# A change to a kernel

A Trainium2 kernel in raw Bass. Each change is traced through the code before it is run; then its result is given, and at the end why.

## The inputs

From the reference program:

~~~python
kernel_name = 'mk_conv_attn_hybrid_d4_conv_nhwc768_r4_392624'
~~~

The reference program's inputs, by name, type and shape:

~~~text
x: float32 [8, 32, 32, 192]
L0_conv_Wqkv: float32 [192, 576]
L0_conv_bqkv: float32 [576]
L0_conv_Wproj: float32 [192, 192]
L0_conv_bproj: float32 [192]
L0_conv_rel_pos_h: float32 [64, 16]
L0_conv_rel_pos_w: float32 [64, 16]
L1_conv_qkv_w: float32 [144, 48]
L1_conv_proj_w: float32 [192, 192]
L1_conv_proj_b: float32 [192]
L2_attn_w_qkv: float32 [192, 576]
L2_attn_w_proj: float32 [192, 192]
L2_attn_b_proj: float32 [192]
L2_ffn_Wd: float32 [16, 192]
L2_ffn_Wg: float32 [4, 16]
L2_ffn_We: float32 [4, 16, 16]
L2_ffn_be: float32 [4, 16]
L2_ffn_Wu: float32 [192, 16]
L2_ffn_gamma: float32 [192]
L3_attn_Wq: float32 [192, 192]
L3_attn_Wk: float32 [192, 192]
L3_attn_Wv: float32 [192, 192]
L3_attn_Wp: float32 [192, 192]
L3_attn_bp: float32 [192]
L3_attn_tvk: float32 [30, 16]
L3_attn_thk: float32 [30, 16]
L3_attn_tvv: float32 [30, 16]
L3_attn_thv: float32 [30, 16]
L3_ffn_gate_w: float32 [192, 6]
L3_ffn_gate_b: float32 [6]
L3_ffn_w1: float32 [6, 192, 768]
L3_ffn_b1: float32 [6, 768]
L3_ffn_w2: float32 [6, 768, 192]
L3_ffn_b2: float32 [6, 192]
~~~

## The kernel

This version passes the check below. Parts that the changes do not touch are left out, as marked.

~~~python
from contextlib import ExitStack
import numpy as np
import concourse.bass as bass
from concourse import mybir
F32 = mybir.dt.float32
BF16 = mybir.dt.bfloat16
U32, I32 = mybir.dt.uint32, mybir.dt.int32
ALU = mybir.AluOpType
ACT = mybir.ActivationFunctionType
AX = mybir.AxisListType.X
B, HW, C = 8, 1024, 192
NH, D = 12, 16
P = 128
T = HW // P
G, CG = 2, 96
HEADS = B * NH
# ... lines 17 to 25 left out
    def sb(self, name, shape, dt=F32):
        return self.ctx.enter_context(self.nc.sbuf_tensor(f"{self.name}_{name}", shape, dt))
# ... lines 28 to 42 left out
class Norm:
    def __init__(self, st, kind, eps, X, ident, gavg, J, bank, filled, emptied, rows=CG, early=False):
        self.early = early
        self.kind, self.eps, self.X, self.ident, self.gavg = kind, eps, X, ident, gavg
        self.J, self.bank, self.filled, self.emptied = J, bank, filled, emptied
        self.tok = st.sb("tok", [P, T, C])
        self.xnT = st.sb("xnT", [rows, G, HW])
# ... lines 50 to 159 left out
def project_flat(nc, X, flat, cst, Wqkv):
    J, NB = 4 + 2 * T, 6
    COLS = ((0, 2 * C), (2 * C, 3 * C))
    with Stage(nc, "flat") as st:
# ... lines 164 to 168 left out
        norm = Norm(st, "gn", GN_EPS, X, cst["ident"], cst["gavg"], J, bank, filled, emptied, rows=CG + 1)
        w = st.sb("w", [CG + 1, G, 3 * C])
        rows = [st.sb(f"rows{i}", [P, 4, 3 * C]) for i in range(2)]
        s_w = st.sem("weights_loaded")
        s_ones = st.sem("ones_ready")
        s_st = [st.sem(f"rows{i}_stored") for i in range(2)]
        block = st.block()
        @block.sync
        def _(sp):
            sp.dma_start(w[:, :, :], Wqkv).then_inc(s_w, 16)
            with sp.Fori(0, B) as b:
                for i in range(2):
                    for e in range(2):
                        sp.wait_ge(emptied[e], J // 2 * b + 2 + 4 * (i + 1))
                    for c in range(3):
                        sp.dma_start(flat[c, b, 512 * i:512 * i + 512, :].rearrange("(t p) c -> p t c", p=P),
                                     rows[i][:, :, c * C:(c + 1) * C]).then_inc(s_st[i], 16)
# ... lines 186 to 206 left out
        def empty(eng, which, copy, b):
            for t in range(T):
                n = 4 + 2 * t + which
                c0, c1 = COLS[which]
                if t % 4 == 0:
                    eng.wait_ge(s_st[t // 4], 48 * b)
                eng.wait_ge(filled, J * b + n + 1)
                copy(rows[t // 4][:, t % 4, c0:c1], bank(n)[:, 0:c1 - c0]).then_inc(emptied[which], 1)
# ... lines 215 to 245 left out
def rel_pieces(kind, axis, f, bank, stage, w):
    rows = 3 * w
    if kind == "L0" and axis == 0:
        return [(stage[0:rows, 512 * f:512 * f + 512], bank[0:rows, 0:512])]
    if kind == "L0":
        dst = stage[0:rows, :].rearrange("p (a c) -> p c a", a=32)[:, 16 * f:16 * f + 16, :]
        return [(dst, bank[0:rows, 0:512].rearrange("p (c a) -> p c a", c=16))]
    if axis == 0:
        n0, n1 = ((0, 342), (342, 683), (683, 1024))[f]
        return [(stage[0:rows, n0:n1], bank[0:rows, 0:n1 - n0])]
    c0, c1 = ((0, 11), (11, 21), (21, 31))[f]
    dst = stage[0:rows, 1:HW].rearrange("p (a c) -> p c a", a=33)[:, c0:c1, :]
    out = [(dst, bank[0:rows, 0:33 * (c1 - c0)].rearrange("p (c a) -> p c a", c=c1 - c0))]
    if f == 0:
        out.append((stage[0:rows, 0:1], bank[0:rows, 363:364]))
# ... lines 261 to 281 left out
def relative_terms(nc, kind, scr, w):
# ... lines 283 to 291 left out
    J, NB, NU = len(jobs), 8, 2
    with Stage(nc, f"{kind}R") as st:
# ... lines 294 to 309 left out
        def _(sp):
            def load(u, gr):
                for g in range(G):
                    for i in range(NI):
                        sp.dma_start(qT[u][:, g * NI + i, :],
                                     scr["q"][bass.ds((gr * NI + i) * NH + 6 * g, 6), :, :].rearrange("h r n -> (h r) n")).then_inc(s_q[u], 16)
# ... lines 316 to 340 left out
        def _(pool):
            first, rows, cols = (0, 32, 32) if kind == "L0" else (1, 33, 31)
            for gr in range(B // NI):
# ... lines 344 to 348 left out
                nc.gpsimd.tensor_copy(qC[u][:, :, first:HW].rearrange("p g (c a) -> p g c a", c=cols),
                                      qT[u][:, :, first:HW].rearrange("p g (a c) -> p g c a", a=rows)).then_inc(s_qc, 1)
# ... lines 351 to 374 left out
        def empty(eng, which):
            with eng.Fori(0, B // NI // NU) as i:
                for u in range(NU):
                    gr = i * NU + u
                    for n, (h, ax, j, _, _, pieces) in enumerate(jobs):
                        if n % 2 != which:
                            continue
                        if j < 2:
                            eng.wait_ge(s_out[ax], 16 * PIECES * NG * (2 * gr + h))
                        eng.wait_ge(filled, J * gr + n + 1)
# ... lines 385 to 406 left out
def project_heads(nc, kind, X, VH, scr, cst, w):
# ... lines 408 to 411 left out
    with Stage(nc, f"{kind}A") as st:
# ... lines 413 to 421 left out
        else:
            qk = [st.sb(n, [P, NH, T, D]) for n in ("q_rows", "k_rows")]
# ... lines 424 to 429 left out
        firstv = st.sb("firstv", [1, 2, D])
# ... lines 431 to 438 left out
        def _(sp):
# ... lines 440 to 449 left out
            def load_rows(b):
                for c in range(3):
                    src = scr["flat"][c, b, :, :].rearrange("t (c d) -> (t c) d", d=D)
                    dst = qk[c][:, :, :, :] if c < 2 else VH[:, bass.ds(b * NH, NH), :, :]
                    sp.dma_start(dst.rearrange("p j t d -> p (j t) d"),
                                 src.rearrange("(j p) d -> p j d", p=P)).then_inc(s_rows[c] if c < 2 else s_v, 16)
            def store(b):
                for n, dst, src in ((NK, scr["q"], qT), (NV, scr["k"], kT)):
# ... lines 458 to 463 left out
                    for g in range(G):
                        sp.dma_start(dst[bass.ds(b * NH + 6 * g, 6), :, :].rearrange("h r n -> (h r) n"),
# ... lines 466 to 514 left out
        def empty(eng, which, b, last):
            def copy(dst, src):
                return nc.scalar.copy(dst, src) if which == 0 else nc.vector.tensor_copy(dst, src)
            if kind == "L0":
                eng.wait_ge(s_rows[which], 16 * (b + 1))
                eng.wait_ge(filled, J * b)
                copy(qs[which][:, :, :].rearrange("p t (j d) -> p j t d", j=NH), qk[which][:, :, :, :]).then_inc(s_tok[which], 1)
            for n in range(NQ + which, J, 2):
                if kind == "L3" and not last:
                    if which == 1 and n == NQ + 1:
                        norm.dve_stats(nc, eng, b + 1)
                    if which == 0 and n == NQ + 4:
                        norm.act_std(nc, eng, b + 1)
                    if which == 1 and n == NQ + 5:
                        norm.dve_tok(nc, eng, b + 1, J * b + 4)
                eng.wait_ge(filled, J * b + n + 1)
                if n < NV:
                    isk, g, f = n >= NK, n % 4 // 2, n % 2
                    if n < NQ + 2:
                        eng.wait_ge(s_qk_out, 64 * b)
# ... lines 535 to 541 left out
                else:
                    t = n - NV
                    copy(VH[:, bass.ds(b * NH, NH), t, :], bank(n)[:, 0:C].rearrange("p (h d) -> p h d", h=NH)).then_inc(emptied[which], 1)
                if kind == "L3" and which == 1 and n == NV - 1:
                    eng.wait_ge(emptied[0], J // 2 * b + NV // 2)
                    eng.wait_ge(emptied[1], J // 2 * b + NV // 2)
                    nc.vector.tensor_scalar(kT[:, :, 0:1], kT[:, :, 0:1], first[:, 0:1], first[:, 1:2],
                                            ALU.add, ALU.add).then_inc(s_first, 1)
                if kind == "L3" and which == 1 and n == NV + 1:
                    eng.wait_ge(emptied[0], J // 2 * b + NV // 2 + 1)
                    v0 = VH[0:1, bass.ds(b * NH, NH), 0, :]
                    nc.vector.tensor_tensor(v0, v0, bc(firstv[:, 0, :], 1, NH), ALU.add).then_inc(s_fv, 1)
                    eng.wait_ge(s_fv, 2 * b + 1)
                    nc.vector.tensor_tensor(v0, v0, bc(firstv[:, 1, :], 1, NH), ALU.add).then_inc(s_fv, 1)
# ... lines 556 to 567 left out
        @block.vector
        def _(dve):
            dve.wait_ge(s_w, nw[0])
            def image(b, last):
                if kind == "L3":
                    norm.dve(nc, dve, b)
                empty(dve, 1, b, last)
            if kind == "L3":
                norm.dve_stats(nc, dve, 0)
                norm.dve_tok(nc, dve, 0)
# ... lines 578 to 584 stand in the diff
        TERMS = [((0, 1, 0, 32), (32, 0, own, 16)) for own in (16, 0)]
    else:
        TERMS = [((0, 1, 0, 16), (16, 1, 16, 15), (31, 0, 16, 1), (32, 0, own, 16)) for own in (0, 17)]
# ... lines 588 to 596 stand in the diff
        RAW = [st.sb(f"raw{i}", [P, HW]) for i in range(2)]
        KQ = [st.sb(f"kq{i}", [P, 2, P]) for i in range(2)]
# ... lines 599 to 605 stand in the diff
        ON = [st.sb(f"ON{f}", [P, 8, D] if L0 else [P, 4, 64]) for f in range(2)]
        OT = [st.sb(f"OT{f}", [P, HQ]) for f in range(2)]
        gather = st.sb("gather", [P, TW])
        MR = st.sb("max_rows", [T, P], BF16)
        R = st.ps("R", [P, 2 * NR, HQ])
        O = st.ps("O", [P, 2, 512])
        s_c = st.sem("constants_loaded")
        s_one = st.sem("ones_set")
        s_oh = st.sem("marks_copied")
        s_ld = [st.sem(f"head_loaded{i}") for i in range(2)]
# ... lines 616 to 619 left out
        s_va = st.sem("values_ready")
# ... lines 621 to 629 left out
        s_exp = st.sem("probs_ready")
        s_pv = st.sem("batch_summed")
        s_ot = st.sem("sums_copied")
        s_tr = st.sem("sums_transposed")
        s_pew = st.sem("tensor_wait_passed")
        s_dn = st.sem("reciprocal_ready")
        s_on = st.sem("unit_normalised")
        s_po = [st.sem(f"sums_stored{f}") for f in range(2)]
        s_re = st.sem("image_piece_reordered")
        block = st.block()
# ... lines 640 to 646 stand in the diff
            with eng.Fori(1, last) as i:
                for u in range(n):
# ... lines 649 to 655 stand in the diff
        def score_pair(u, j):
            p = (u + 2 * j) % NR
            return R[:, 2 * p:2 * p + 2, :]
        def max_pair(u, j):
            p = (u + 2 * j + 1) % NR
            return R[:, 2 * p:2 * p + 2, :]
        def max_tile(H, u, i, j):
# ... lines 663 to 674 stand in the diff
                pos(sp, s_kq, 4 * (H - 1))
                sp.sem_inc(s_spw, 1)
                pos(sp, s_tq, 4 * (H - 1))
                sp.sem_inc(s_spw, 1)
                raw, kq, h3 = RAW[u % 2], KQ[u % 2], u % 3
                sp.dma_start(kq[:, 0, :], scr["k"][H, :, :].rearrange("d (c n) -> (d c) n", n=P)).then_inc(s_ld[u % 2], 16)
                sp.dma_start(kq[:, 1, :], scr["q"][H, :, :].rearrange("d (c n) -> (d c) n", n=P)).then_inc(s_ld[u % 2], 16)
                i3 = i * (NS // 3) + u // 3
                for h in range(2):
                    for dst, ax, first, n in TERMS[h]:
                        sp.dma_start(raw[HALF[h] + dst:HALF[h] + dst + n, :],
                                     scr[f"rel{ax}"][i3, 3 * first + h3:3 * (first + n - 1) + h3 + 1:3, :]).then_inc(s_ld[u % 2], 16)
                    sp.dma_start(raw[HALF[h] + QH:HALF[h] + 64, :], scr["q"][H, :, :]).then_inc(s_ld[u % 2], 16)
            def store_parts(H, u):
# ... lines 689 to 692 left out
                parts, pk = scr["parts"][u % NU, :, :, :].rearrange("b d (c n) -> (d c) b n", n=P), PK[u % 2]
                sp.dma_start(parts[:, 3:6, :], pk[:, 0:5:2, :]).then_inc(s_pks, 16)
                sp.dma_start(parts[:, 1:3, :], pk[:, 1:4:2, :]).then_inc(s_pks, 16)
                sp.dma_start(parts[:, 0:7:6, :], pk[:, 1:3, :]).then_inc(s_pks, 16)
            def place(H, u):
# ... lines 698 to 702 left out
                for h in range(2):
                    keys = slice(HQ * h, HQ * h + HQ)
                    sp.dma_start(KS[u % NU][HALF[h] + QH:HALF[h] + 64, 0, :], parts[3 * D:4 * D, keys]).then_inc(s_kd, 16)
                    sp.dma_start(KS[u % NU][HALF[h]:HALF[h] + QH, 1, :], parts[4 * D:7 * D, keys]).then_inc(s_kd, 16)
                    sp.dma_start(QS[u % NU][HALF[h]:HALF[h] + QH, 3, :], parts[0:3 * D, :]).then_inc(s_kd, 16)
            def row(H, u):
# ... lines 709 to 715 left out
                for h in range(2):
                    sp.dma_start(QS[u % NU][HALF[h] + QH:HALF[h] + MH, 3, :], scr["max"]).then_inc(s_mr, 16)
            def store_sums(H, u):
                for f in range(UNITS):
                    sp.wait_ge(s_on, UNITS * H + f + 1)
                    sp.sem_inc(s_spw, 1)
                    o = u % 2 if L0 else f
                    rows = scr[f"sums{kind}"][H, :, :] if L0 else scr[f"sums{kind}"][H, HQ * f:HQ * f + HQ, :]
                    sp.dma_start(rows.rearrange("(q p) d -> p q d", p=P), ON[o][:, :, :]).then_inc(s_po[o], 16)
            def reorder(b, j):
                src = scr["sumsL0"][bass.ds(b * NH, NH), :, :].rearrange("h n d -> (h n) d").rearrange("(m j) d -> j m d", j=NH)
                dst = scr["tokens"][b, :, :].rearrange("t (c d) -> (t c) d", d=D).rearrange("(j m) d -> j m d", j=NH)
                sp.dma_start(dst[j, :, :], src[j, :, :]).then_inc(s_re, 16)
            load(0, 0, 0)
            load(1, 1, 0)
            for n in range(3):
                store_parts(n, n)
                place(n, n)
                load(n + 2, n + 2, 0)
# ... lines 735 to 747 stand in the diff
                    store_sums(H - 1, u - 1)
                if L0 and u >= 1 and (not isinstance(i, int) or i >= 1):
                    if u == 1:
                        for f in range(2):
                            sp.wait_ge(s_po[f], 16 * NH // 2 * i)
# ... lines 753 to 762 stand in the diff
            if L0:
                for j in range(NH):
                    reorder(B - 1, j)
                sp.wait_ge(s_re, 16 * HEADS)
        @block.gpsimd
        def _(pool):
# ... lines 769 to 775 stand in the diff
            def prepare(H, u, i):
                def step(ins, s, n):
# ... lines 778 to 784 stand in the diff
                pool.sem_inc(s_passed, 1)
                step(nc.gpsimd.tensor_copy(pk[:, 0:2, :], kq[:, :, :]), s_kq, 1)
                step(nc.gpsimd.tensor_tensor(kq[:, :, :], kq[:, :, :], pk[:, 0:2, :], ALU.subtract), s_kq, 2)
                step(nc.gpsimd.tensor_copy(pk[:, 2:4, :], kq[:, :, :]), s_kq, 3)
                nc.gpsimd.tensor_tensor(pk[:, 4, :], kq[:, 0, :], pk[:, 2, :], ALU.subtract).then_inc(s_kq, 1)
                pos(pool, s_st, 8 * (H - NU + 1))
                pool.sem_inc(s_passed, 1)
                step(nc.gpsimd.tensor_copy(q[:, 0, :], raw[:, :]), s_tq, 1)
                step(nc.gpsimd.tensor_tensor(raw[:, :], raw[:, :], q[:, 0, :], ALU.subtract), s_tq, 2)
# ... lines 794 to 802 stand in the diff
                values(n, n)
            def steps(H, u, i):
                nxt = ahead(H, u, i, 3)
                if nxt is not None:
                    prepare(*nxt)
                nxt = ahead(H, u, i, 2)
                if nxt is not None:
                    values(nxt[0], nxt[1])
            groups(pool, steps)
        @block.tensor
        def _(pe):
            pe.wait_ge(s_oh, 1)
            pe.wait_ge(s_one, 1)
            def max_scores(pair, H, u, t):
                if t == 0:
                    pe.wait_ge(s_kd, 96 * (H + 1))
# ... lines 819 to 825 stand in the diff
                pair = score_pair(u, j)
# ... lines 827 to 834 stand in the diff
                pos(pe, s_mc, H)
# ... lines 836 to 853 stand in the diff
                pe.wait_ge(s_ot, g + 1)
                pe.sem_inc(s_pew, 1)
                for q in range(4):
                    mm = nc.tensor.matmul(O[:, bank, q * TW:(q + 1) * TW], OT[bank][:, q * P:(q + 1) * P], gather[:, :],
                                          start=True, stop=True)
                mm.then_inc(s_tr, 1)
            for n in range(14):
                pos(pe, s_mx, n - 2)
                p = n % NR
                max_scores(R[:, 2 * p:2 * p + 2, :], n // T, n // T, n % T)
# ... lines 864 to 866 left out
            def steps(H, u, i):
                started = not isinstance(H, int) or H >= 1
                for j in range(8):
                    if j == 0:
                        pe.wait_ge(s_mr, 32 * (H + 1))
                    if isinstance(H, int) and 8 * H + j + 12 >= T * HEADS:
                        pe.wait_ge(s_exp, 8 * H + j - 2)
                    else:
                        pe.wait_ge(s_mx, 8 * H + j + 13)
                    if L0:
                        scores(u, j, j // 2, j % 2)
                    else:
                        scores(u, j, j % 4, j // 4)
                    tile = max_tile(H, u, i, j)
# ... lines 881 to 890 stand in the diff
                            bank = u % 2 if L0 else 0
                            pos(pe, s_on, H - 1 if L0 else 2 * H - 1)
                            max_rows(nxt[0], nxt[1], bank)
                    if j == 3 and started:
                        if L0:
                            turn(H - 1, (u - 1) % 2)
                        else:
                            turn(2 * H - 1, 1)
# ... lines 899 to 906 stand in the diff
            def copy_sums(g, bank, done):
                act.wait_ge(s_pv, done)
                pos(act, s_tr, g - 1)
                nc.scalar.copy(OT[bank][:, :], O[:, bank, :]).then_inc(s_ot, 1)
# ... lines 911 to 924 stand in the diff
                dve.wait_ge(s_mf, T * H + t + 1)
                nc.vector.tensor_reduce(nmax[:, u % 2, t:t + 1], pair.rearrange("p j n -> p (j n)"), AX, ALU.max,
                                        negate=True).then_inc(s_mx, 1)
            def copy_rows(H, bank):
                dve.wait_ge(s_mt, H + 1)
                pos(dve, s_mo, 16 * H)
                nc.vector.tensor_copy(MR[:, :], O[0:T, bank, 0:P]).then_inc(s_mc, 1)
            def normalise(g, H, u, f):
                bank = u % 2 if L0 else f
                dve.wait_ge(s_tr, g + 1)
                if L0:
                    o = O[:, bank, 0:4 * TW].rearrange("p (q f w) -> p f q w", q=4, f=2)
                    den = rden[:, bank, :].rearrange("p (f q) -> p f q", f=2)
                    nc.vector.reciprocal(den, o[:, :, :, D]).then_inc(s_dn, 1)
                    dve.wait_ge(s_dn, g + 1)
                    pos(dve, s_po[bank], 16 * (H // 2) if isinstance(H, int) else 8 * (H - u % 2))
                    nc.vector.tensor_tensor(ON[bank][:, :, :].rearrange("p (f q) d -> p f q d", f=2), o[:, :, :, 0:D],
                                            den.to_broadcast([P, 2, 4, D]), ALU.mult).then_inc(s_on, 1)
                    return
                o = O[:, bank, 0:4 * TW].rearrange("p (q w) -> p q w", q=4)
                den = rden[:, bank, 0:4]
                nc.vector.reciprocal(den, o[:, :, D]).then_inc(s_dn, 1)
                dve.wait_ge(s_dn, g + 1)
                pos(dve, s_po[bank], 16 * H)
                nc.vector.tensor_tensor(ON[bank][:, :, :], o[:, :, D + 1:TW], den.to_broadcast([P, 4, 64]), ALU.mult)
                nc.vector.tensor_tensor(VH[:, H, 4 * f:4 * f + 4, :], o[:, :, 0:D], den.to_broadcast([P, 4, D]),
                                        ALU.mult).then_inc(s_on, 1)
            for n in range(14):
                p = n % NR
                take_max(R[:, 2 * p:2 * p + 2, :], n // T, n // T, n % T)
                if n == T - 1:
                    copy_rows(0, 0)
            def steps(H, u, i):
                for j in range(8):
                    tile = max_tile(H, u, i, j)
                    if tile is not None:
                        take_max(max_pair(u, j), tile[0], tile[1], tile[3])
                    if j == 2:
                        nxt = ahead(H, u, i, 1)
# ... lines 964 to 974 stand in the diff
        ring = st.ps("ring", [P, NB, 512])
        a = [st.sb(f"a{i}", [P, T, C]) for i in range(2)]
        aT = st.sb("aT", [CG, G, HW])
        wp = st.sb("wp", [CG, G, C])
        bias = st.sb("bias", [P, C])
        dram = source[0] == "dram"
        s_w = st.sem("weights_loaded")
        s_a = [st.sem(f"source_ready{i}") for i in range(2)]
        filled = st.sem("bank_filled")
        s_tr = [st.sem("transposed_scalar"), st.sem("transposed_vector")]
# ... lines 985 to 1034 left out
        def _(act):
            with act.Fori(0, B // 2) as i:
                for u in range(2):
                    b = i * 2 + u
                    if not dram:
                        act.wait_ge(filled, J * b)
                        nc.scalar.copy(a[u][:, :, :].rearrange("p t (h d) -> p h t d", h=NH),
                                       source[1][:, bass.ds(b * NH, NH), :, :]).then_inc(s_a[u], 1)
# ... lines 1043 to 1056 left out
def project_dilated(nc, X, planes, cst, Wqkv):
    MT = 3
    J, NB = 4 + 2 * MT * 2, 6
    with Stage(nc, "L1A") as st:
# ... lines 1061 to 1092 left out
        def empty(eng, which, copy, b):
            eng.wait_ge(s_st, 32 * MT * b)
            for m in range(2 * MT):
                n = 4 + 2 * m + which
                eng.wait_ge(filled, J * b + n + 1)
# ... lines 1098 to 1108 left out
def attend_dilated(nc, planes, y, cst):
    NSET, KK, PL, R3 = 3, 9, 8, 3
    PAD = 3
    S = 32 + 2 * PAD
    N, U2 = 12, 24
    HQ = 512
    ROWS = 16
    GR = 32 * R3
    with Stage(nc, "L1B") as st:
        Q = [st.sb(f"Q{i}", [P, HW]) for i in range(NSET)]
        raw = [[st.sb(f"raw{c}{i}", [P, HW]) for c in range(2)] for i in range(2)]
        Kp = [st.sb(f"K{i}", [P, S, S]) for i in range(NSET)]
        Vp = [st.sb(f"V{i}", [P, S, S]) for i in range(NSET)]
        prod = [st.sb(f"qk{i}", [P, R3, HQ]) for i in range(2)]
        part = [st.sb(f"av{i}", [P, R3, HQ]) for i in range(2)]
        acc = [st.sb(f"av_sum{i}", [P, R3, HQ]) for i in range(2)]
        Ssb = [st.sb(f"scores{i}", [GR, 4, P]) for i in range(2)]
        E_ = [st.sb(f"E{i}", [P, 4, KK, PL]) for i in range(2)]
        AT = [st.sb(f"AT{i}", [GR, HQ]) for i in range(2)]
        Ysb = [st.sb(f"ysum{i}", [P, 4, P]) for i in range(2)]
        yst = [st.sb(f"y{i}", [P, PL, 4, D]) for i in range(2)]
# ... lines 1130 to 1134 left out
        S_ = st.ps("S", [P, HQ])
# ... lines 1136 to 1140 left out
        s_c = st.sem("constants_loaded")
# ... lines 1142 to 1149 left out
        s_exp = st.sem("probs_ready")
# ... lines 1151 to 1162 left out
        def pos(eng, s, v):
            if v > 0:
                eng.wait_ge(s, v)
# ... lines 1166 to 1173 left out
        def _(sp):
            for dst, src in ((planesum[:, :, :], cst["planesum"]), (close[:, :], cst["close"]), (spread[:, :, :], cst["spread"])):
                sp.dma_start(dst, src).then_inc(s_c, 16)
            def load(n):
                pos(sp, s_cp, n - 1)
                pos(sp, s_prod, 6 * (n - NSET + 1))
                for c, dst in enumerate((Q[n % NSET], raw[n % 2][0], raw[n % 2][1])):
                    sp.dma_start(dst[:, :], planes[n * 384 + c * P:n * 384 + (c + 1) * P, :]).then_inc(s_ld[n % NSET], 16)
            def store(U):
                sp.wait_ge(s_y, U + 1)
                sp.dma_start(y[U // 2 * PL:(U // 2 + 1) * PL, HQ * (U % 2):HQ * (U % 2 + 1), :].rearrange("l (p t) d -> p l (t d)", t=4),
# ... lines 1185 to 1187 left out
            for U in range(U2):
                if U % 2 == 0 and U // 2 + 2 < N:
# ... lines 1190 to 1197 left out
        def _(pool):
            for U in range(U2):
# ... lines 1200 to 1202 left out
                for j in range(R3):
                    m = R3 * U + j
                    pos(pool, s_sc, m - 1)
                    q = Q[n % NSET][:, HQ * hf:HQ * hf + HQ].rearrange("p (y x) -> p y x", x=32)
# ... lines 1207 to 1209 left out
        def _(pe):
            pe.wait_ge(s_c, 48)
# ... lines 1212 to 1227 left out
            def turn_probs(U):
                pe.wait_ge(s_exp, U + 1)
# ... lines 1230 to 1286 left out
        def _(act):
            act.wait_ge(s_z, 1)
            def pad(n):
# ... lines 1290 to 1292 left out
                nc.scalar.copy(Kp[n % NSET][:, PAD:PAD + 32, PAD:PAD + 32], raw[n % 2][0][:, :].rearrange("c (y x) -> c y x", y=32))
                nc.scalar.copy(Vp[n % NSET][:, PAD:PAD + 32, PAD:PAD + 32],
                               raw[n % 2][1][:, :].rearrange("c (y x) -> c y x", y=32)).then_inc(s_cp, 1)
# ... lines 1296 to 1299 left out
            def exp(U):
                act.wait_ge(s_sub, U + 1)
                nc.scalar.activation(E_[U % 2][:, :, :, :], E_[U % 2][:, :, :, :], ACT.Exp, scale=float(D) ** -0.5).then_inc(s_exp, 1)
# ... lines 1303 to 1307 left out
            def copy_sums(U):
                act.wait_ge(s_id, U + 1)
                pos(act, s_ty, U - 1)
                nc.scalar.copy(Ysb[U % 2][:, :, :], Y[:, :].rearrange("k (p t) -> k t p", t=4)).then_inc(s_ye, 1)
# ... lines 1312 to 1317 left out
            for U in range(U2):
                if U % 2 == 0 and U // 2 + 2 < N:
# ... lines 1320 to 1322 left out
                if U >= 1:
                    copy_sums(U - 1)
# ... lines 1325 to 1328 left out
            copy_sums(U2 - 1)
        @block.vector
        def _(dve):
# ... lines 1332 to 1347 left out
            def denominators(U):
                dve.wait_ge(s_exp, U + 1)
                step(nc.vector.tensor_reduce(sm[U % 3][:, :, :], E_[U % 2][:, :, :, :].rearrange("p t k l -> p t l k"), AX, ALU.add))
                step(nc.vector.reciprocal(sm[U % 3][:, :, :], sm[U % 3][:, :, :]))
            def weigh(U, j):
# ... lines 1353 to 1356 left out
                dst = acc[U % 2] if j == 0 else part[j - 1]
                nc.vector.tensor_tensor(image(dst[:, :, :]), image(Wp[:, :, :]), neighbours(Vp[n % NSET], n, hf, j),
                                        ALU.mult).then_inc(s_av, 1)
            def add(U, j):
# ... lines 1361 to 1364 left out
                i = nc.vector.tensor_tensor(a, a, part[j - 1][:, :, :], ALU.add)
# ... lines 1366 to 1370 left out
            def normalise(U):
                dve.wait_ge(s_ty, U + 1)
                pos(dve, s_out[U % 2], 16 * (U // 2))
                nc.vector.tensor_tensor(yst[U % 2][:, :, :, :].rearrange("p l t d -> p t l d"),
                                        YT[:, :].rearrange("p (t l d) -> p t l d", t=4, l=PL),
                                        sm[U % 3][:, :, :].to_broadcast([P, 4, PL, D]), ALU.mult).then_inc(s_y, 1)
            shift(0)
            denominators(0)
            for U in range(U2):
# ... lines 1380 to 1388 left out
                if U >= 1:
                    normalise(U - 1)
            normalise(U2 - 1)
LM = 16
NGRP = B * G
def landmark_scores(nc, X, QT, BKall, K2, T3, cst, w):
    J, NB = 4 + 8 + T, 4
    with Stage(nc, "L2A") as st:
# ... lines 1397 to 1511 left out
        def empty(eng, which, b, last):
            for n in range(4 + which, J, 2):
                if not last:
                    if n == 5:
                        norm.dve_stats(nc, eng, b + 1)
                    if n == 8:
                        norm.act_std(nc, eng, b + 1)
                    if n == 9:
                        norm.dve_tok(nc, eng, b + 1, J * b + 4)
                eng.wait_ge(filled, J * b + n + 1)
                if n < 12:
                    g, f = n % 4 // 2, n % 2
                    if n < 6:
                        eng.wait_ge(s_pass, 2 * b)
                    dst, src, sc = (qT if n < 8 else kT)[:, g, f * 512:(f + 1) * 512], bank(n)[0:CG, :], 0.25 if n < 8 else 1.0
                else:
                    if n < 14:
                        eng.wait_ge(s_pool, 2 * b)
# ... lines 1530 to 1704 left out
def landmark_outputs(nc, X, QT, BKall, M2, cst, Wp):
    J = 20
    with Stage(nc, "L2C") as st:
# ... lines 1708 to 1720 left out
        s_exp = st.sem("probs_ready")
# ... lines 1722 to 1771 left out
        def _(act):
            with act.Fori(0, B) as b:
                act.wait_ge(filled, J * b)
                nc.scalar.copy(q2[:, :, :], QT[:, bass.ds(b * G, G), :]).then_inc(s_tr[0], 1)
                for n in range(4):
                    act.wait_ge(s_sub, 4 * b + n + 1)
                    nc.scalar.activation(E_[:, n, :], E_[:, n, :], ACT.Exp).then_inc(s_exp, 1)
# ... lines 1779 to 1782 left out
        def _(dve):
            with dve.Fori(0, B) as b:
# ... lines 1785 to 1791 left out
                for n in range(4):
                    dve.wait_ge(s_exp, 4 * b + n + 1)
# ... lines 1794 to 1952 left out
def relative_outputs(nc, X, VH, scr, cst, w):
    W = (33, 31)
    TR = 4
    M = 3 * D
# ... lines 1957 to 1965 left out
    with Stage(nc, "L3C") as st:
# ... lines 1967 to 1970 left out
        PR = st.sb("sums", [P, NH, T, 64])
        PI = st.sb("sums_by_triple", [P, TR, T, 64 * 3])
        vs = st.sb("pv", [P, T, C])
# ... lines 1974 to 1987 left out
        def _(sp):
# ... lines 1989 to 1991 left out
            with sp.Fori(0, B) as b:
                sp.wait_ge(s_pi, TR * b)
                sp.sem_inc(s_sp, 1)
                for h in range(NH):
                    sp.dma_start(PR[:, h, :, :], scr["sumsL3"][b * NH + h, :, :].rearrange("(t p) r -> p t r", p=P)).then_inc(s_ld, 16)
        @block.gpsimd
        def _(pool):
            pool.wait_ge(s_w, 64)
            with pool.Fori(0, B) as b:
# ... lines 2001 to 2004 left out
                pool.wait_ge(s_ld, 16 * NH * (b + 1))
# ... lines 2006 to 2056 left out
        def _(act):
            with act.Fori(0, B) as b:
                act.wait_ge(filled, J * b)
                nc.scalar.copy(vs[:, :, :].rearrange("p t (h d) -> p h t d", h=NH), VH[:, bass.ds(b * NH, NH), :, :]).then_inc(s_vs, 1)
                for tr in range(TR):
                    for j in range(6):
# ... lines 2063 to 2066 left out
                        rows = (99, 99, 93, 93, M, M)[j]
                        dst = (ST[j // 2][tr % 2][:, j % 2 * 512:(j % 2 + 1) * 512] if j < 4
                               else oT[:, tr, (j - 4) * 512:(j - 3) * 512])
                        nc.scalar.copy(dst, ring[0:rows, n % NB, :]).then_inc(emptied[0], 1)
        @block.vector
        def _(dve):
            with dve.Fori(0, B) as b:
                for tr in range(TR):
                    dve.wait_ge(emptied[0], NA * b + 6 * tr + 6)
                    for r, (ax, _, f) in enumerate(rel):
# ... lines 2077 to 2080 left out
                        pieces = rel_pieces("L3", ax, f, ring[:, n % NB, :], oT[:, tr, :], D)
# ... lines 2082 to 2094 left out
def experts(nc, X, cst, w, scr):
# ... lines 2096 to 2106 left out
    with Stage(nc, "L3F") as st:
        H = st.ps("H", [P, 4, 512])
# ... lines 2109 to 2123 left out
        before = st.sb("before", [32, 33])
        thr, upto, iota = st.sb("thresholds", [P, 16]), st.sb("upto", [P, NE, NE]), st.sb("iota", [P, max(NT)])
        S, oh1, oh2, M, V, tmp = (st.sb(n, [P, MAXT, NE]) for n in ("S", "first", "second", "both", "slots", "chosen"))
# ... lines 2127 to 2166 left out
        def pos(eng, s, v):
            if v > 0:
                eng.wait_ge(s, v)
# ... lines 2170 to 2172 left out
        def _(sp):
# ... lines 2174 to 2178 left out
            for g in range(NG):
                dst = scr[f"rows{g}"].rearrange("(p r) c -> p (r c)", p=P)
# ... lines 2181 to 2183 left out
            def load_rows(i):
# ... lines 2185 to 2188 left out
                src = scr[f"rows{g}"][TILE * (i - FIRST[g]):TILE * (i - FIRST[g] + 1), :].rearrange("(p h) c -> p h c", h=2)
# ... lines 2190 to 2214 left out
        def _(pool):
            nc.gpsimd.memset(ones[:, :], 1.0)
            nc.gpsimd.memset(hm[0][:, :, :], 0.0).then_inc(s_set, 1)
            for g, (b0, n) in enumerate(ROUTES):
                pool.wait_ge(s_rt, g + 1)
                pool.wait_ge(s_zf[g], 16 * -(-2 * NT[g] // ROWS))
                for t in range(b0 * T, (b0 + n) * T):
                    for k in range(2):
                        nc.gpsimd.indirect_dma_start(scr[f"rows{g}"], bass.IndirectOffsetOnAxis(POS[k][:, t:t + 1], 0),
# ... lines 2224 to 2233 left out
        def _(pe):
# ... lines 2235 to 2268 left out
            def turn(i):
                pe.wait_ge(s_xl[i % NB], 32 * (i // NB + 1))
                pos(pe, s_xt, i)
                for part in range(2):
                    for h in range(2):
                        mm = nc.tensor.transpose(TRP[:, part * TILE + h * P:part * TILE + (h + 1) * P],
                                                 xg[i % NB][:, h, part * P:(part + 1) * P], cst["ident"][:, :])
                mm.then_inc(s_tr, 1)
            def hidden(i):
# ... lines 2278 to 2284 left out
                for m in range(FM // 2):
                    for half in range(2):
                        rows, o = slice(64 * half, 64 * half + 64), m + 3 * half
                        mm = nc.tensor.matmul(H[:, HB[o], HC[o]:HC[o] + TILE], wb[rows, W1B + m * P:W1B + (m + 1) * P], xt[rows, 1, :],
# ... lines 2289 to 2352 left out
        def _(dve):
# ... lines 2354 to 2369 left out
            def normalise(b):
                dve.wait_ge(s_std, b + 1)
                step(VE.reciprocal(rstd[b % 2][:, :], rstd[b % 2][:, :]))
                for t in range(T):
                    i = VE.tensor_scalar(XN[:, b * T + t, :], X[:, b * T + t, :], mv[b % 2][:, t, 0:1], rstd[b % 2][:, t:t + 1],
                                         ALU.subtract, ALU.mult)
                i.then_inc(s_tok, 1)
# ... lines 2377 to 2434 left out
            normalise(0)
            for b in range(B):
                if b + 2 < B:
                    stats(b + 2)
                if b + 1 < B:
                    normalise(b + 1)
# ... lines 2441 to 2468 left out
def build(nc, w, out):
    with ExitStack() as ctx:
        X = ctx.enter_context(nc.sbuf_tensor("X", [P, B * T, C], F32))
# ... lines 2472 to 2489 left out
        def part(prefix):
            return {k[len(prefix):]: v for k, v in w.items() if k.startswith(prefix)}
        scr = {"q": dram("scr_q", [HEADS, D, HW]), "k": dram("scr_k", [HEADS, D, HW]),
               "rel0": dram("scr_rel0", [HEADS // 3, 99, HW]), "rel1": dram("scr_rel1", [HEADS // 3, 96, HW])}
        scr["max"] = nc.dram_tensor("scr_max", [1, HW], BF16, kind="Internal").ap()
        scr["parts"] = nc.dram_tensor("scr_parts", [NBUF, 7, D, HW], BF16, kind="Internal").ap()
        scr["sumsL0"] = dram("scr_sumsL0", [HEADS, HW, D])
        scr["flat"] = dram("scr_flat", [3, B, HW, C])
        scr["tokens"] = dram("scr_tokens", [B, HW, C])
        with nc.sbuf_tensor("VH0", [P, HEADS, T, D], F32) as VH:
            project_flat(nc, X, scr["flat"], cst, w["L0_Wqkv"])
            project_heads(nc, "L0", X, VH, scr, cst, part("L0_"))
            relative_terms(nc, "L0", scr, part("L0_"))
            attend(nc, "L0", VH, scr, cst)
        project_out(nc, "L0C", X, ("dram", scr["tokens"]), w["L0_Wproj"], w["L0_bproj"], cst)
        planes, y = dram("scr_planes", [B * 4 * 144, HW]), dram("scr_y", [96, HW, D])
# ... lines 2506 to 2509 left out
        with ExitStack() as held:
            QT = held.enter_context(nc.sbuf_tensor("L2_QT", [CG, NGRP, HW], F32))
            BK, K2, T3, M2 = (held.enter_context(nc.sbuf_tensor(f"L2_{n}", [CG, NGRP, CG], F32)) for n in ("BK", "K2", "T3", "M2"))
            landmark_scores(nc, X, QT, BK, K2, T3, cst, part("L2_"))
            landmark_inverse(nc, K2, T3, M2, cst)
            landmark_outputs(nc, X, QT, BK, M2, cst, w["L2_Wproj"])
        low_rank_experts(nc, X, cst, part("L2F_"))
        scr["sumsL3"] = dram("scr_sumsL3", [HEADS, HW, 64])
        with nc.sbuf_tensor("VH3", [P, HEADS, T, D], F32) as VH:
            project_heads(nc, "L3", X, VH, scr, cst, part("L3_"))
            relative_terms(nc, "L3", scr, part("L3_"))
            attend(nc, "L3", VH, scr, cst)
            relative_outputs(nc, X, VH, scr, cst, part("L3_"))
        for g, (_, n) in enumerate(ROUTES):
            scr[f"rows{g}"] = dram(f"scr_rows{g}", [TILE * route_tiles(n), C])
            scr[f"outs{g}"] = dram(f"scr_outs{g}", [TILE * route_tiles(n), C])
        experts(nc, X, cst, part("L3F_"), scr)
# ... lines 2527 to 2533 left out
def constants():
# ... lines 2535 to 2545 left out
    side = np.where(m < 512, 0, 16)
    own = (row - side == np.arange(17)[:, None]) & (row >= 0)
# ... lines 2548 to 2559 left out
    ch = np.arange(P) // D
# ... lines 2561 to 2578 left out
def key_marks(both, own, first):
    half = [np.concatenate([both[:, 512 * h:512 * h + 512], own[first[h]:first[h] + 16, 512 * h:512 * h + 512],
                            np.zeros((D, 512), bool)]) for h in range(2)]
    return np.concatenate(half).astype(np.float32)
def value_table(rows, width, own):
    idx = np.clip(np.arange(width)[:, None] - np.arange(own)[None, :], -14, 14) + 15
    idx = np.concatenate([idx, np.zeros((width, 1), int)], 1)
    o = np.zeros((width, 3, own + 1, 3, D), np.float32)
    for h in range(3):
        o[:, h, :, h] = rows[idx]
    return o.reshape(width * 3, own + 1, 3 * D)
def head_table(rows):
    o = np.zeros((6, D, 2, len(rows), 3), np.float32)
    for h in range(6):
        o[h, :, h // 3, :, h % 3] = rows.T
    return o.reshape(CG, 2, -1)
def layouts(i):
    o = {"x": i["x"].reshape(B, HW, C)}
    e = np.arange(3 * D)
    order = (e % D) * 3 + e // D
    cols = np.stack([h * 3 * D + order[c::3] for c in range(3) for h in range(NH)]).reshape(-1)
# ... lines 2600 to 2622 left out
    for n in ("tvv", "thv"):
        o[f"L3_{n}0"] = i[f"L3_attn_{n}"][0].reshape(1, D)
# ... lines 2625 to 2649 left out
~~~

## The check

Each version is built for the chip and then run in the instruction-level simulator with its race detector on. The run must end, and the outputs must be finite and agree with the reference within bounds. A version can fail by a data race, a semaphore race, a deadlock, NaN or inf, wrong values, a read of memory that it has not written, or a refusal by the build. The simulator fills memory that was never written with NaN and refuses most reads of bytes that still belong to an earlier tile.

## Change 1, to the kernel above

~~~diff
--- before.py
+++ after.py
@@ -578,7 +578,7 @@
             with dve.Fori(0, B - 1) as b:
                 image(b, False)
             image(B - 1, True)
-NBUF = 6
+NBUF = 4
 def attend(nc, kind, VH, scr, cst):
     L0 = kind == "L0"
     if L0:
@@ -588,9 +588,9 @@
     LOADS = 16 * (2 + 2 * len(TERMS[0]) + 2)
     CT = 32 if L0 else 64
     TW = 34 if L0 else 81
-    NU, HQ, NPT, NR = NBUF, 512, 6, 3
+    NU, HQ, NPT, NR = NBUF, 512, 8, 3
     UNITS = 1 if L0 else 2
-    NS = NH if L0 else NU
+    NS = NH
     QH, MH = 3 * D, 3 * D + 1
     HALF = (0, 64)
     with Stage(nc, f"{kind}B") as st:
@@ -599,7 +599,7 @@
         PK = [st.sb(f"kq_parts{i}", [P, 5, P], BF16) for i in range(2)]
         QS = [st.sb(f"QS{u}", [P, 4, HW], BF16) for u in range(NU)]
         KS = [st.sb(f"KS{u}", [P, 2, HQ], BF16) for u in range(NU)]
-        VA = [st.sb(f"VA{i}", [P, T, CT]) for i in range(3)]
+        VA = [st.sb(f"VA{i}", [P, T, CT]) for i in range(NU)]
         PT = st.sb("PT", [P, NPT, 2, HQ])
         nmax = st.sb("nmax", [P, 2, T])
         rden = st.sb("rden", [P, 2, 8])
@@ -640,7 +640,7 @@
         def pos(eng, s, v):
             if not isinstance(v, int) or v > 0:
                 eng.wait_ge(s, v)
-        def groups(eng, steps, n=NU):
+        def groups(eng, steps, n=NS):
             last = HEADS // n - 1
             for u in range(n):
                 steps(u, u, 0)
@@ -649,7 +649,7 @@
                     steps(i * n + u, u, i)
             for u in range(n):
                 steps(last * n + u, u, last)
-        def ahead(H, u, i, n, N=NU):
+        def ahead(H, u, i, n, N=NS):
             if isinstance(H, int) and H + n >= HEADS:
                 return None
             return H + n, (u + n) % N, i + (u + n) // N
@@ -663,12 +663,12 @@
             nxt = ahead(H, u, i, 1 if j < 2 else 2)
             return None if nxt is None else nxt + ((j + 6) % T,)
         def batch_slots(b):
-            return [(2 * b + s, b, s) if L0 else (2 * b + s, 2 * (b % 2) + s, b // 2) for s in range(2)]
+            return [(4 * b + s, 2 * b + s // 2, s % 2) if L0 else (4 * b + s, s, b) for s in range(4)]
         @block.sync
         def _(sp):
             sp.dma_start(RAW[0][:, 0:HQ], cst[f"marks{kind}"]).then_inc(s_c, 16)
             sp.dma_start(gather[:, :], cst[f"gather{kind}"]).then_inc(s_c, 16)
-            for u in range(3):
+            for u in range(NU):
                 sp.dma_start(VA[u][:, :, D:CT], cst[f"tail{kind}"]).then_inc(s_c, 16)
             sp.wait_ge(s_oh, 1)
             def load(H, u, i):
@@ -735,13 +735,13 @@
                 if n == 1:
                     row(0, 0)
             def steps(H, u, i):
-                nxt = ahead(H, u, i, 3, NS)
+                nxt = ahead(H, u, i, 3)
                 if nxt is not None:
                     store_parts(nxt[0], nxt[1])
-                nxt = ahead(H, u, i, 1, NS)
+                nxt = ahead(H, u, i, 1)
                 if nxt is not None:
                     row(nxt[0], nxt[1])
-                nxt = ahead(H, u, i, 3, NS)
+                nxt = ahead(H, u, i, 3)
                 if nxt is not None:
                     place(nxt[0], nxt[1])
                 if not isinstance(H, int) or H >= 1:
@@ -753,10 +753,10 @@
                         sp.sem_inc(s_spw, 1)
                     for j in (u - 1,) if u < NS - 1 else (u - 1, u):
                         reorder(i - 1, j)
-                nxt = ahead(H, u, i, 5, NS)
+                nxt = ahead(H, u, i, 5)
                 if nxt is not None:
                     load(*nxt)
-            groups(sp, steps, NS)
+            groups(sp, steps)
             store_sums(HEADS - 1, HEADS - 1)
             for f in range(2):
                 sp.wait_ge(s_po[f], 16 * HEADS * UNITS // 2)
@@ -769,7 +769,7 @@
             for u in range(NU):
                 c = nc.gpsimd.memset(KS[u][:, 1, :], 1.0)
             c.then_inc(s_one, 1)
-            pool.wait_ge(s_c, 32 + 16 * 3)
+            pool.wait_ge(s_c, 32 + 16 * NU)
             for u in range(NU):
                 c = nc.gpsimd.tensor_copy(KS[u][:, 0, :], RAW[0][:, 0:HQ])
             c.then_inc(s_oh, 1)
@@ -778,7 +778,7 @@
                     ins.then_inc(s, 1)
                     pool.wait_ge(s, 4 * H + n)
                     pool.sem_inc(s_passed, 1)
-                raw, kq, pk, q = RAW[u % 2], KQ[u % 2], PK[u % 2], QS[u]
+                raw, kq, pk, q = RAW[u % 2], KQ[u % 2], PK[u % 2], QS[u % NU]
                 pool.wait_ge(s_ld[u % 2], LOADS // 2 * (H - u % 2) + LOADS)
                 pool.sem_inc(s_passed, 1)
                 pos(pool, s_pks, 48 * (H - 1))
@@ -794,9 +794,9 @@
                 step(nc.gpsimd.tensor_copy(q[:, 1, :], raw[:, :]), s_tq, 3)
                 nc.gpsimd.tensor_tensor(q[:, 2, :], raw[:, :], q[:, 1, :], ALU.subtract).then_inc(s_tq, 1)
             def values(H, u):
-                pos(pool, s_pv, 4 * (H - 2))
+                pos(pool, s_pv, 2 * (H - NU + 1))
                 pool.sem_inc(s_passed, 1)
-                nc.gpsimd.tensor_copy(VA[u % 3][:, :, 0:D], VH[:, H, :, :]).then_inc(s_va, 1)
+                nc.gpsimd.tensor_copy(VA[u % NU][:, :, 0:D], VH[:, H, :, :]).then_inc(s_va, 1)
             for n in range(3):
                 prepare(n, n, 0)
             for n in range(2):
@@ -819,7 +819,7 @@
                     pe.wait_ge(s_tq, 4 * (H + 1))
                 for h in range(2):
                     rows = slice(HALF[h], HALF[h] + 64)
-                    mm = nc.tensor.matmul(pair[:, h, :], QS[u][rows, 0, t * P:(t + 1) * P], KS[u][rows, 0, :],
+                    mm = nc.tensor.matmul(pair[:, h, :], QS[u % NU][rows, 0, t * P:(t + 1) * P], KS[u % NU][rows, 0, :],
                                           start=True, stop=True)
                 mm.then_inc(s_mf, 1)
             def scores(u, j, kp, f):
@@ -827,8 +827,8 @@
                 for part, (n, side) in enumerate(((64, 0), (64, 0), (64, 0), (MH, 1))):
                     for h in range(2):
                         rows = slice(HALF[h], HALF[h] + n)
-                        mm = nc.tensor.matmul(pair[:, h, :], KS[u][rows, side, kp * P:(kp + 1) * P],
-                                              QS[u][rows, part, f * HQ:(f + 1) * HQ], start=(part == 0), stop=(part == 3))
+                        mm = nc.tensor.matmul(pair[:, h, :], KS[u % NU][rows, side, kp * P:(kp + 1) * P],
+                                              QS[u % NU][rows, part, f * HQ:(f + 1) * HQ], start=(part == 0), stop=(part == 3))
                 mm.then_inc(s_st, 1)
             def max_rows(H, u, bank):
                 pe.wait_ge(s_mx, T * (H + 1))
@@ -836,18 +836,18 @@
                 pe.sem_inc(s_pew, 1)
                 nc.tensor.transpose(O[0:T, bank, 0:P], nmax[:, u % 2, :], cst["ident"][:, :]).then_inc(s_mt, 1)
             def pv(H, u, b):
-                pe.wait_ge(s_exp, 8 * H + 2 * b + 2)
+                pe.wait_ge(s_exp, 8 * H + 4 * b + 4)
                 if b == 0:
                     pe.wait_ge(s_va, H + 1)
                     if not isinstance(H, int) or H + 1 < HEADS:
                         pe.wait_ge(s_mc, H + 2)
-                if b == 0 or (b == 2 and not L0):
-                    pos(pe, s_on, H - 1 if L0 else 2 * H + b // 2 - 1)
+                if b == 0 or not L0:
+                    pos(pe, s_on, H - 1 if L0 else 2 * H + b - 1)
                 pe.sem_inc(s_pew, 1)
                 for slot, kp, f in batch_slots(b):
                     for h in range(2):
                         c, bank = (2 * f + h, u % 2) if L0 else (h, f)
-                        mm = nc.tensor.matmul(O[c * CT:(c + 1) * CT, bank, :], VA[u % 3][:, kp + 4 * h, :],
+                        mm = nc.tensor.matmul(O[c * CT:(c + 1) * CT, bank, :], VA[u % NU][:, kp + 4 * h, :],
                                               PT[:, (8 * u + slot) % NPT, h, :], start=(kp == 0), stop=(kp == 3))
                 mm.then_inc(s_pv, 1)
             def turn(g, bank):
@@ -881,10 +881,10 @@
                     if tile is not None:
                         pos(pe, s_exp, 8 * H + j)
                         max_scores(max_pair(u, j), tile[0], tile[1], tile[3])
-                    if j % 2 == 0 and j >= 4:
-                        pv(H, u, (j - 4) // 2)
-                    if j % 2 == 0 and j < 4 and started:
-                        pv(H - 1, (u - 1) % NU, 2 + j // 2)
+                    if j == 6:
+                        pv(H, u, 0)
+                    if j == 2 and started:
+                        pv(H - 1, (u - 1) % NS, 1)
                     if j == 2:
                         nxt = ahead(H, u, i, 1)
                         if nxt is not None:
@@ -899,8 +899,7 @@
                     if j == 7 and not L0:
                         turn(2 * H, 0)
             groups(pe, steps)
-            for b in (2, 3):
-                pv(HEADS - 1, NU - 1, b)
+            pv(HEADS - 1, NS - 1, 1)
             turn(UNITS * HEADS - 1, 1)
         @block.scalar
         def _(act):
@@ -911,14 +910,14 @@
             def steps(H, u, i):
                 for j in range(8):
                     act.wait_ge(s_st, 8 * H + j + 1)
-                    pos(act, s_pv, 4 * H + j // 2 - 2)
+                    pos(act, s_pv, 2 * H + j // 4 - 1)
                     nc.scalar.activation(PT[:, (8 * u + j) % NPT, :, :], score_pair(u, j), ACT.Exp).then_inc(s_exp, 1)
                     if j == 2 and (not isinstance(H, int) or H >= 1):
-                        copy_sums(UNITS * H - 1, (u - 1) % 2 if L0 else 1, 4 * H)
+                        copy_sums(UNITS * H - 1, (u - 1) % 2 if L0 else 1, 2 * H)
                     if j == 6 and not L0:
-                        copy_sums(2 * H, 0, 4 * H + 2)
+                        copy_sums(2 * H, 0, 2 * H + 1)
             groups(act, steps)
-            copy_sums(UNITS * HEADS - 1, 1, 4 * HEADS)
+            copy_sums(UNITS * HEADS - 1, 1, 2 * HEADS)
         @block.vector
         def _(dve):
             def take_max(pair, H, u, t):
@@ -964,11 +963,11 @@
                         if nxt is not None:
                             copy_rows(nxt[0], u % 2 if L0 else 0)
                     if j == 3 and (not isinstance(H, int) or H >= 1):
-                        normalise(UNITS * H - 1, H - 1, (u - 1) % NU, 1)
+                        normalise(UNITS * H - 1, H - 1, (u - 1) % NS, 1)
                     if j == 7 and not L0:
                         normalise(2 * H, H, u, 0)
             groups(dve, steps)
-            normalise(UNITS * HEADS - 1, HEADS - 1, NU - 1, 1)
+            normalise(UNITS * HEADS - 1, HEADS - 1, NS - 1, 1)
 def project_out(nc, name, X, source, Wp, bp, cst):
     with Stage(nc, name) as st:
         J, NB = 4 + T, 6
~~~

### Trace

**Step 1. The hunks in order.**
- `NBUF` 6→4: the first dimension of `scr["parts"]`, and `NU`.
- `NPT` 6→8, `NS = NH` for both kinds: PT slots, unroll length.
- `VA` gets `NU` (4) buffers, was 3.
- `groups`/`ahead` default to `NS` (12).
- `batch_slots`: four slots per batch, two batches per head.
- VA tail loads loop over `NU`; the `s_c` wait becomes `32 + 16 * NU`.
- The sync `steps` drops explicit `NS` arguments.
- `prepare`, `max_scores`, `scores`: `QS`/`KS` by `u % NU`.
- `values`: `s_pv` threshold `2 * (H - NU + 1)`, buffer `u % NU`.
- `pv`: waits on `s_exp`, `s_on`; calls at j=6 and at j=2 of the next head; one tail call.
- Scalar: `s_pv` thresholds for PT reuse and `copy_sums`.
- Vector: `(u - 1) % NS`, `NS - 1`.

**Step 2. Indices under u = 0..11.** HEADS = 96, so `last` = 7 and the loop covers i = 1..6. H = 12i+u, and 12 is divisible by 2, 3 and 4, so u%2, u%3, u%4 equal H%2, H%3, H%4. At u=0, `(u - 1) % NS` = 11, and 11%4 = 3, 11%2 = 1, matching H-1. In `load`, `i3 = i * 4 + u // 3` = H//3. The largest symbolic H is 83; `ahead` by 5 gives 88, below 96. The tail has H=95, u=11: VA[3], bank 1, which is what `copy_sums(..., 1, ...)` and `normalise(..., NS - 1, 1)` use for L0.

**Step 3. Space.** QS loses 2×8192 bytes per partition, KS 2×2048. PT gains 8192, VA at most 2048. The total falls.

**Step 4. PT slots.** `(8 * u + j) % 8` = j. Do batches match scores? L0 scores use kp=j//2, f=j%2; `(4b+s, 2b+s//2, s%2)` gives the same. L3 uses j%4, j//4; `(4b+s, s, b)` agrees. kp=0 comes first and kp=3 last in each (f,h), so start and stop are right. In L0 each c = 2f+h is its own 32-partition quadrant, so no start clears another open group; in L3 the c are 64-partition halves and f selects the bank.

Reuse: exp(H,j) overwrites head H-1's slot j. For j<4, pv(H-1,0) is increment 2H-1, and `2 * H + j // 4 - 1` = 2H-1. For j≥4 it is 2H, pv(H-1,1). H=0 gives -1 and 0, no wait, on first-written slots. H=1, j=0 waits for 1. Reads: pv(H,b) waits `8 * H + 4 * b + 4`, exactly its last slot. Exact on both sides.

**Step 5. VA.** `values(H)` overwrites head H-4's buffer. Its threshold 2(H-3) covers every pv of heads 0..H-4; H=4 waits for 2, both pv of head 0. pv(H,0) waits `s_va` H+1. Columns D:CT of all four buffers come from the tail DMAs; increments are 2×16 + 4×16 = 96, and the Pool wait is 32+64 = 96. Every byte read is written first.

**Step 6. QS and KS.** `prepare(H)` waits `s_st` 8(H-3): scores of heads 0..H-4 finished, and TensorE completes in order, so the earlier max_scores of H-4 are finished too. `place(H+3)` in sync step H overwrites KS and QS part 3 of head H-1. Its waits, lines 698–702, are left out. Could they leave a gap? In the same step `row(H+1)` goes first. It has to follow `copy_rows(H+1)` for its data (lines 709–715 are left out), which follows `max_rows(H+1)` at PE step H, j=2, after all scores of H-1. On that chain the overwrite is ordered.

`parts[u % NU]`: `store_parts(H+3)` overwrites what `place(H-1)` read; lines 689–692 are left out. PE waited `s_kd` 96·H for head H-1 at step H-3, j=2, and the sync queue has since passed `store_sums(H-2)`, which needs a later `s_on`. That read has landed.

**Step 7. O banks.** L0: pv(H,0) writes bank H%2; head H-2 normalised means `s_on` H-1, the wait used. `max_rows(H+1)` also lands in bank u%2 at j=2, and pv(H,0), now at j=6, waits `s_mc` H+2, its copy-out. L3: bank b was last unit 2(H-1)+b, needing count 2H+b-1, the value in `pos(pe, s_on, ...)`. `max_rows` in bank 0 waits 2H-1. While ScalarE copies bank 1 of H-1 after `s_pv` 2H, PE moves to bank 0 and `turn(2H-1, 1)` waits `s_ot`. The unit-0 copy waits 2H+1, which is pv(H,0). No two engines meet in a bank.

**Step 8. Could it deadlock?** PE step H:
- j=2 max_scores of head H+2 needs `prepare(H+2)`, which needs `s_st` 8(H-1), done; and `place(H+2)`, issued in sync step H-1 after `row(H)`, fed by PE step H-1, j=2.
- j=2 pv(H-1,1) needs exp count 8H; the `s_pv` waits of exp(H-1,4..7) need only pv(H-2,1), at step H-1, j=2.
- j=5 max_scores needs exp(H,4), which needs pv(H-1,1), already issued at j=2.
- ScalarE at j=2 stops in `copy_sums` for 2H, supplied at PE j=2, where PE needs only exp up to (H,1).
- L3, ScalarE at j=6 stops for 2H+1; PE gets to pv(H,0) with exp up to (H,5). `turn(2H,0)` at j=7 then has its `s_ot`.
- VectorE j=3 and j=7 wait for turns at PE j=3 and j=7, after the maxima those PE steps need: `s_mx` 8H+j+13 is the tile of j-2.
- Pool: `values(H+2)` at step H needs pv of H-2, done at PE step H-1, j=2; `prepare(H+3)` next needs scores of H-1. PE step H+1, j=2 is the first to need it.
- `load(H+5)` needs prepare(H+3), which needs only PE step H-1.

Tail: PE after head 95 does pv(95,1), needing exp 768, then the turn; ScalarE's last copy waits 192 = 2·96. No cycle appears.

**Step 9. R pairs.** `(u + 2j) % 3` with u wrapping 11→0 continues modulo 3, as 12 is a multiple of 3, so score j reuses the max pair of j-2, covered by `s_mx` 8H+j+13. In the drain, no tile exists from 8H+j+12 = 768, and the wait `8 * H + j - 2` covers score j-3, the last user. Sound.

**Step 10. Semaphore mixing.** `place(H+3)` adds to `s_kd` only after `row(H+1)`, so after PE's j=2 wait for head H+2, which stands before `max_rows` in program order. `s_pv` and `s_exp` each have one producing queue. `s_pew` is now incremented less often; no printed line waits on its count. The left-out lines cannot be checked for that.

**Step 11. Weighing.** Thresholds, slot maps and tails agree for both kinds. The riskiest access is exp overwriting PT one head later, closed by `pos(act, s_pv, 2 * H + j // 4 - 1)`; next is `place` into four buffers instead of six, ordered behind `row`. The remaining doubt lies in the left-out waits. The forecast is that the version passes.

Verdict before the run: it passes the check (chance of passing: 88 in 100).

### Result

The version passed the check. It also gave the right result on a Trainium2 chip.

## Why change 1 passed

A near version failed with a data race:

~~~text
PsumBankConflict: PSUM bank conflict (core 0): DVE READ(L0B_R) and the earlier PE WRITE(L0B_R) both use PSUM bank 0, partitions 0-31, and nothing orders them: the earlier instruction is PE instruction #1588 and engine DVE is only synchronized with PE instructions through #1581.
Prior Instruction I-4677 :  PE Matmult out=[dt.float32@L0B_R_set:[[3072, 128], [1, 512]]] in=[dt.bfloat16@L0B_QS0_set+3072:[[4096, 49], [1, 512]], dt.bfloat16@L0B_KS0_set+512:[[1024, 49], [1, 128]]] start_tensor_calc=False stop_tensor_calc=True tile_size=(64, 128) tile_position=(0, 0) 
[cut]
~~~

From that version to this one (the hunks that bear on the fault; 10 others are left out):

~~~diff
--- before.py
+++ after.py
@@ -641,5 +641,5 @@
             if not isinstance(v, int) or v > 0:
                 eng.wait_ge(s, v)
-        def groups(eng, steps, n=NU):
+        def groups(eng, steps, n=NS):
             last = HEADS // n - 1
             for u in range(n):
@@ -650,5 +650,5 @@
             for u in range(n):
                 steps(last * n + u, u, last)
-        def ahead(H, u, i, n, N=NU):
+        def ahead(H, u, i, n, N=NS):
             if isinstance(H, int) and H + n >= HEADS:
                 return None
~~~

`score_pair` and `max_pair` rotate three PSUM pairs by `(u + 2 * j) % NR`, so `u` must keep its value modulo 3 across the wrap. The code's rule is therefore that the unroll length be a multiple of `NR = 3`. `groups(eng, steps, n=NS)` with `NS = NH` gives 12; the old `NU` of 6 also fitted. Across 11→0, the max pair of j=7 is (11+14+1)%3 = 2, which the next head's score reuses at j=1, behind `pe.wait_ge(s_mx, 8 * H + j + 13)`, the tile of two steps before.

The near version unrolled by `NU` = 4. After u=3 the j=7 max tile lies in pair (3+14+1)%3 = 0, and u=0, j=0 scores go to pair 0 at once. If H=4, that wait asks for 45, but this is the 46th tile. The message fits: the PE write uses `L0B_QS0_set+3072` (part 3, f=0), `L0B_KS0_set+512` (side 1, kp=0) and PSUM bank 0. Matmul #1588 is seven after #1581, the seventh of eight score matmuls if waits are not counted. The DVE read is likely `take_max` of that j=7 tile; the cut message does not print it. A PSUM skill page calls two engines on one bank and quadrant at once an error. The near version on a chip: not run.

The trace in hindsight. The forecast was right. Step 9 decided it: "12 is a multiple of 3" is the fact the near version lacks. Step 8 has the Pool order turned round: step H runs `prepare` for head H+3 before `values` for head H+2, not after it; its conclusion still holds. Step 11 ranked exp into `PT` as the riskiest access, while the run shows the `R` rotation was the nearer break; Step 9 closed that in one line and did not work through a wrap that fails. Step 6 rested on the left-out waits of `place`, `row` and `store_parts`, and Step 10 left uses of `s_pew` open. The pass settles these for the check, and the chip run gave the right result.

To carry over. When an unroll length changes, check every index taken modulo a constant from the unrolled counter: where the counter enters with factor 1, as in `(u + 2 * j) % NR`, the length must be a multiple of that constant, here `NR` = 3, or the rotation jumps at the wrap and the old waits cover the wrong slot.
